# Layer-norm statistics moved from bn_stats/bn_aggr on Vector to accumulator outputs split between the Vector and Scalar engines

A Trainium2 kernel in raw Bass, reviewed for correctness before it was run.

## The reference

~~~python
import numpy as np
import jax
import jax.numpy as jnp
def _softmax(x, axis=-1):
    return jax.nn.softmax(x, axis=axis)
def _gelu(x):
    return jax.nn.gelu(x, approximate=True)
def _silu(x):
    return jax.nn.silu(x)
def _sigmoid(x):
    return jax.nn.sigmoid(x)
def _layernorm(x, axis=-1, eps=1e-05):
    m = jnp.mean(x, axis=axis, keepdims=True)
    v = jnp.var(x, axis=axis, keepdims=True)
    return (x - m) / jnp.sqrt(v + eps)
def _scatter_add(tgt, idx, src, axis=0):
    return tgt.at[idx].add(src)
def _segment_sum(src, seg, n):
    return jax.ops.segment_sum(src, seg, n)
kernel_name = 'mk_gnn_resnorm_d1_gnn_r8_53576c'
def setup_inputs(seed: int=0):
    np.random.seed(seed)
    _w = jnp.asarray
    def _rec_inputs():
        import jax
        import jax.numpy as jnp
        _gk = jax.random.key(seed)
        x = -0.0003713 + 1 * jax.random.normal(jax.random.fold_in(_gk, 1), (6250, 128), jnp.float32)
        src = jax.random.randint(jax.random.fold_in(_gk, 2), (200000,), 0, 6250, jnp.int32)
        dst = jnp.minimum((6250 * jax.random.uniform(jax.random.fold_in(_gk, 3), (200000,)) ** 2.0).astype(jnp.int32), 49999)
        _o = jnp.argsort(dst, stable=True)
        src = src[_o]
        dst = dst[_o]
        edge_attr_128 = 2.93046e-05 + 1.00006 * jax.random.normal(jax.random.fold_in(_gk, 12), (200000, 128), jnp.float32)
        return (x, src, dst, edge_attr_128)
    x, src, dst, edge_attr_128 = _rec_inputs()
    def _L0_gnn_setup():
        import jax, jax.numpy as jnp
        import numpy as np
        N = 12500
        E = 80000
        V_IN = 128
        U_IN = 64
        HID = 128
        B = 128
        key = jax.random.key(seed)
        ks = jax.random.split(key, 9)
        x = jax.random.normal(ks[0], (N, V_IN), dtype=jnp.float32)
        edge_index = jax.random.randint(ks[1], (2, E), 0, N, dtype=jnp.int64)
        edge_attr = jax.random.normal(ks[2], (E, HID), dtype=jnp.float32)
        u = jax.random.normal(ks[3], (B, U_IN), dtype=jnp.float32)
        batch = jnp.sort(jax.random.randint(ks[4], (N,), 0, B, dtype=jnp.int64))
        fan_in1 = V_IN + HID + U_IN
        W1 = jax.random.normal(ks[5], (fan_in1, HID), dtype=jnp.float32) / np.sqrt(fan_in1)
        b1 = jnp.zeros((HID,), dtype=jnp.float32)
        W2 = jax.random.normal(ks[6], (HID, HID), dtype=jnp.float32) / np.sqrt(HID)
        b2 = jnp.zeros((HID,), dtype=jnp.float32)
        return {'x': x, 'edge_index': edge_index, 'edge_attr': edge_attr, 'u': u, 'batch': batch, 'W1': W1, 'b1': b1, 'W2': W2, 'b2': b2}
    _L0_gnn_all = _L0_gnn_setup()
    _L0_gnn_in = {k: v for k, v in _L0_gnn_all.items() if k in ('u', 'W1', 'b1', 'W2', 'b2')}
    del _L0_gnn_all
    return {'x': x, 'src': src, 'dst': dst, 'edge_attr_128': edge_attr_128, 'L0_gnn_u': _L0_gnn_in['u'], 'L0_gnn_W1': _L0_gnn_in['W1'], 'L0_gnn_b1': _L0_gnn_in['b1'], 'L0_gnn_W2': _L0_gnn_in['W2'], 'L0_gnn_b2': _L0_gnn_in['b2']}
def reference(x, src, dst, edge_attr_128, L0_gnn_u, L0_gnn_W1, L0_gnn_b1, L0_gnn_W2, L0_gnn_b2):
    import jax
    import jax.numpy as jnp
    def _L0_gnn_ref(x, edge_index, edge_attr, u, batch, W1, b1, W2, b2):
        import jax, jax.numpy as jnp
        import numpy as np
        N = 12500
        E = 80000
        V_IN = 128
        U_IN = 64
        HID = 128
        B = 128
        col = edge_index[1]
        agg = jax.ops.segment_sum(edge_attr, col, num_segments=x.shape[0])
        h = jnp.concatenate([x, agg, u[batch]], axis=1)
        h = jax.nn.relu(h @ W1 + b1)
        return h @ W2 + b2
    edge_index = jnp.stack([src, dst])
    batch0 = jnp.zeros((6250,), jnp.int32)
    x = _layernorm(x + _L0_gnn_ref(x, edge_index, edge_attr_128, L0_gnn_u, batch0, L0_gnn_W1, L0_gnn_b1, L0_gnn_W2, L0_gnn_b2), axis=-1)
    return x
_drawn_inputs = setup_inputs
def setup_inputs(seed=0):
    import zlib
    import numpy as np
    out = dict(_drawn_inputs(seed))
    spreads = {'L0_gnn_b1': (0.0, 0.1), 'L0_gnn_b2': (0.0, 0.1)}
    factors = {}
    for name, (base, spread) in spreads.items():
        noise = np.random.default_rng([zlib.crc32(name.encode()), seed]).standard_normal(out[name].shape)
        drawn = base * np.exp(spread * noise) if base else spread * noise
        out[name] = jnp.asarray(drawn.astype(out[name].dtype))
    for name, factor in factors.items():
        out[name] = (out[name] * factor).astype(out[name].dtype)
    return out
~~~

## The kernel before

This version passed the check below.

~~~python
import concourse.bass as bass
from concourse import mybir
from contextlib import ExitStack
F32 = mybir.dt.float32
I32 = mybir.dt.int32
ALU = mybir.AluOpType
ACT = mybir.ActivationFunctionType
AX = mybir.AxisListType
P = 128
EPS = 1e-5
RUN = 2
WIN = RUN * P
SPAN = 32
TILES = P // SPAN
COLS = 96
GROUPS = 2
WINS = GROUPS * TILES
STEP = WINS * WIN
SLOTS = 8
PAD = 1 << 20
def residual_gnn_layer(nc, x, dst, edge_attr, u, w1, b1, w2, b2, out):
    nodes, feats = x.shape
    edges = edge_attr.shape[0]
    ufeats = u.shape[1]
    full = edges // STEP
    steps = full + 1
    rest = edges - full * STEP
    rest_wins = rest // WIN
    rest_parts = (rest - rest_wins * WIN) // RUN
    assert feats == P and steps <= P and rest and rest % RUN == 0 and PAD > nodes
    rounds = full // SLOTS
    assert full == rounds * SLOTS + 1
    sweeps = -(-nodes // SPAN)
    pair = 2 * P
    blocks = nodes // pair
    last_parts = (nodes - blocks * pair) // 2
    assert nodes == blocks * pair + 2 * last_parts and last_parts
    early = blocks // rounds
    assert early * rounds == blocks and early <= SLOTS // 2
    width = nodes + COLS + SPAN
    edge_full = edge_attr[0:full * STEP, :].rearrange("(s w p r) f -> s p w (r f)", w=WINS, p=P, r=RUN)
    edge_rest = edge_attr[full * STEP:full * STEP + rest_wins * WIN, :].rearrange("(w p r) f -> p w (r f)", p=P, r=RUN)
    edge_last = edge_attr[full * STEP + rest_wins * WIN:edges, :].rearrange("(p r) f -> p (r f)", r=RUN)
    x_full = x[0:blocks * pair, :].rearrange("(b p r) f -> p b (r f)", p=P, r=2)
    x_last = x[blocks * pair:nodes, :].rearrange("(p r) f -> p (r f)", r=2)
    out_full = out[0:blocks * pair, :].rearrange("(b p r) f -> p b (r f)", p=P, r=2)
    out_last = out[blocks * pair:nodes, :].rearrange("(p r) f -> p (r f)", r=2)
    ctx = ExitStack()
    with ctx:
        def sb(name, shape, dt=F32):
            return ctx.enter_context(nc.sbuf_tensor(name, shape, dt))
        def pb(name, shape):
            return ctx.enter_context(nc.psum_tensor(name, shape, F32))
        def sem(name):
            return ctx.enter_context(nc.semaphore(name))
        slots = sb("slots", [P, SLOTS, WINS, RUN * feats])
        tail = sb("tail", [P, WINS, RUN * feats])
        dst_int = sb("dst_int", [steps, WINS, WIN], I32)
        dst_f = sb("dst_f", [steps, WINS, WIN])
        dst_real = sb("dst_real", [steps, WINS, WIN])
        low = sb("low", [steps, WINS])
        high = sb("high", [steps, WINS])
        group_low = sb("group_low", [steps, GROUPS])
        group_high = sb("group_high", [steps, GROUPS])
        bad = sb("bad", [steps, 4, WINS])
        bad_count = sb("bad_count", [steps, 1])
        good = sb("good", [P, 1])
        offset = sb("offset", [steps, WINS])
        row_src = sb("row_src", [steps, GROUPS, TILES, SPAN])
        flag = sb("flag", [1, 1], I32)
        bases = sb("bases", [1, GROUPS, steps], I32)
        edge_node = sb("edge_node", [P, steps, WINS * RUN])
        row_node = sb("row_node", [P, steps, GROUPS])
        iota_int = sb("iota_int", [P, P], I32)
        iota = sb("iota", [P, P])
        iota_span = sb("iota_span", [P, SPAN])
        ident = sb("ident", [P, P])
        ones = sb("ones", [P, P])
        hot = [sb(f"hot{i}", [P, WINS * RUN, SPAN]) for i in range(2)]
        row_hot = [sb(f"row_hot{i}", [P, GROUPS, COLS]) for i in range(2)]
        rows = [sb(f"rows{i}", [P, GROUPS, feats]) for i in range(2)]
        agg_t = sb("agg_t", [P, width])
        x_sb = sb("x_sb", [P, blocks + 1, pair])
        x_t = sb("x_t", [P, blocks + 1, pair])
        w1x = sb("w1x", [P, feats])
        w1a = sb("w1a", [P, feats])
        w1u = sb("w1u", [ufeats, feats])
        w2_sb = sb("w2_sb", [P, feats])
        u_col = sb("u_col", [ufeats, 1])
        b1_col = sb("b1_col", [P, 1])
        bias = sb("bias", [P, 1])
        b2_row = sb("b2_row", [1, feats])
        b2_all = sb("b2_all", [P, feats])
        z = x_sb[:, :, :].rearrange("p b (r f) -> p b r f", r=2)
        hid = [sb(f"hid{i}", [P, pair]) for i in range(2)]
        stats = sb("stats", [P, 2, 2, 6])
        moments = sb("moments", [P, blocks + 1, 2, 2])
        var_eps = sb("var_eps", [P, blocks + 1, 2])
        minus_half = sb("minus_half", [P, 2])
        rstd = sb("rstd", [P, blocks + 1, 2])
        shift = sb("shift", [P, blocks + 1, 2])
        rows_ps = [pb(f"rows_ps{i}", [P, GROUPS, 256]) for i in range(2)]
        cols_ps = [pb(f"cols_ps{i}", [P, GROUPS, 256]) for i in range(2)]
        t_ps = [pb(f"t_ps{i}", [P, 4, P]) for i in range(2)]
        hid_ps = pb("hid_ps", [P, 512])
        y_ps = pb("y_ps", [P, 2, 256])
        edges_in = [sem(f"edges_in{j}") for j in range(SLOTS)]
        tail_zero = sem("tail_zero")
        tail_in = sem("tail_in")
        dst_pad = sem("dst_pad")
        dst_in = sem("dst_in")
        x_in = sem("x_in")
        w_in = sem("w_in")
        iota_made = sem("iota_made")
        ident_made = sem("ident_made")
        ones_made = sem("ones_made")
        agg_zero = sem("agg_zero")
        prep = sem("prep")
        bad_counted = sem("bad_counted")
        bad_summed = sem("bad_summed")
        flag_made = sem("flag_made")
        local_made = sem("local_made")
        row_src_made = sem("row_src_made")
        ids_turned = sem("ids_turned")
        ids_copied = sem("ids_copied")
        bases_turned = sem("bases_turned")
        bases_made = sem("bases_made")
        u_done = sem("u_done")
        bias_made = sem("bias_made")
        b2_spread = sem("b2_spread")
        b2_made = sem("b2_made")
        hot_made = sem("hot_made")
        row_hot_made = sem("row_hot_made")
        level1_done = sem("level1_done")
        rows_copied = sem("rows_copied")
        level2_done = sem("level2_done")
        added0 = sem("added0")
        added1 = sem("added1")
        x_turned = sem("x_turned")
        x_copied = sem("x_copied")
        x_plus_b2 = sem("x_plus_b2")
        hid_done = sem("hid_done")
        hid_made = sem("hid_made")
        y_done = sem("y_done")
        z_made = sem("z_made")
        stats_made = sem("stats_made")
        moments_made = sem("moments_made")
        eps_added = sem("eps_added")
        half_made = sem("half_made")
        rstd_made = sem("rstd_made")
        shift_made = sem("shift_made")
        normed = sem("normed")
        out_stored = sem("out_stored")
        block = ctx.enter_context(nc.Block())
        def block_parts(b):
            return P if b < blocks else last_parts
        def more_sweeps(eng, sweep):
            eng.wait_ge(flag_made, 1)
            enough = eng.value_load(flag[0:1, 0:1], min_val=0, max_val=1)
            with eng.If(enough < 1):
                with eng.Fori(1, sweeps) as k:
                    sweep(k)
        def fills(j):
            return rounds + (1 if j == 0 else 0)
        @block.sync
        def _(sp):
            def load(j, s):
                sp.dma_start(slots[:, j, :, :], edge_full[s]).then_inc(edges_in[j], 16)
            def sweep(k):
                if not isinstance(k, int):
                    sp.wait_ge(level1_done, k * steps)
                for j in range(SLOTS):
                    load(j, j)
                with sp.Fori(0, rounds - 1) as r:
                    for j in range(SLOTS):
                        sp.wait_ge(level1_done, r * SLOTS + (j + 1) + k * steps)
                        load(j, (r + 1) * SLOTS + j)
                sp.wait_ge(level1_done, k * steps + (full - SLOTS))
                load(0, full - 1)
            sp.wait_ge(dst_pad, 1)
            sp.dma_start(dst_int[0:full, :, :], dst[0:full * STEP].rearrange("(s w e) -> s w e", w=WINS, e=WIN)).then_inc(dst_in, 16)
            sp.dma_start(dst_int[full:steps, :, :].rearrange("s w e -> s (w e)")[:, 0:rest],
                         dst[full * STEP:edges].rearrange("(s e) -> s e", s=1)).then_inc(dst_in, 16)
            sweep(0)
            sp.wait_ge(tail_zero, 1)
            if rest_wins:
                sp.dma_start(tail[:, 0:rest_wins, :], edge_rest).then_inc(tail_in, 16)
            if rest_parts:
                sp.dma_start(tail[0:rest_parts, rest_wins, :], edge_last).then_inc(tail_in, 16)
            more_sweeps(sp, sweep)
        tail_loads = 16 * (bool(rest_wins) + bool(rest_parts))
        @block.gpsimd
        def _(pool):
            nc.gpsimd.memset(dst_int[:, :, :], PAD).then_inc(dst_pad, 1)
            nc.gpsimd.iota(iota_int[:, :], [[1, P]], base=0, channel_multiplier=0).then_inc(iota_made, 1)
            nc.gpsimd.memset(ones[:, :], 1.0).then_inc(ones_made, 1)
            pool.wait_ge(ones_made, 1)
            nc.gpsimd.affine_select(out=ident[:, :], in_=ones[:, :], compare_op=ALU.is_equal, fill=0.0,
                                    base=0, pattern=[[-1, P]], channel_multiplier=1).then_inc(ident_made, 1)
            nc.gpsimd.memset(agg_t[:, :], 0.0).then_inc(agg_zero, 1)
            nc.gpsimd.memset(tail[:, :, :], 0.0).then_inc(tail_zero, 1)
            nc.gpsimd.memset(minus_half[:, :], -0.5).then_inc(half_made, 1)
            pool.wait_ge(x_in, 32)
            pool.wait_ge(b2_made, 1)
            def add_b2(b):
                n = P if not isinstance(b, int) else block_parts(b)
                pool.wait_ge(x_turned, b + 1)
                xv = x_sb[0:n, bass.ds(b, 1), :].rearrange("p o (r f) -> p (o r) f", r=2)
                nc.gpsimd.tensor_tensor(xv, xv, b2_all[0:n, :].unsqueeze(1).broadcast_to([n, 2, feats]),
                                        ALU.add).then_inc(x_plus_b2, 1)
            with pool.Fori(0, blocks) as b:
                add_b2(b)
            add_b2(blocks)
            for b in range(1):
                pool.wait_ge(eps_added, 1)
                nc.gpsimd.tensor_tensor(rstd[:, :, :], var_eps[:, :, :],
                                        minus_half[:, 0:1].unsqueeze(1).broadcast_to([P, blocks + 1, 2]),
                                        ALU.pow).then_inc(rstd_made, 1)
        @block.scalar
        def _(act):
            act.dma_start(w1x[:, :], w1[0:feats, :]).then_inc(w_in, 16)
            act.dma_start(w1a[:, :], w1[feats:2 * feats, :]).then_inc(w_in, 16)
            act.dma_start(w1u[:, :], w1[2 * feats:2 * feats + ufeats, :]).then_inc(w_in, 16)
            act.dma_start(w2_sb[:, :], w2).then_inc(w_in, 16)
            act.dma_start(u_col[:, :], u[0:1, :].rearrange("a c -> c a")).then_inc(w_in, 16)
            act.dma_start(b1_col[:, :], b1.rearrange("(c a) -> c a", a=1)).then_inc(w_in, 16)
            act.dma_start(b2_row[:, :], b2.rearrange("(a c) -> a c", a=1)).then_inc(w_in, 16)
            act.dma_start(x_sb[:, 0:blocks, :], x_full).then_inc(x_in, 16)
            act.dma_start(x_sb[0:last_parts, blocks, :], x_last).then_inc(x_in, 16)
            act.wait_ge(u_done, 1)
            nc.scalar.activation(bias[:, :], hid_ps[:, 0:1], ACT.Identity, bias=b1_col[:, :]).then_inc(bias_made, 1)
            act.wait_ge(b2_spread, 1)
            nc.scalar.activation(b2_all[:, :], y_ps[:, 0, 0:feats], ACT.Copy).then_inc(b2_made, 1)
            def copy_rows(i, s, k):
                act.wait_ge(level1_done, k * steps + (s + 1))
                if not (isinstance(s, int) and isinstance(k, int) and s < 2):
                    act.wait_ge(level2_done, k * steps + (s - 1))
                nc.scalar.activation(rows[i][:, :, :], rows_ps[i][:, :, 0:feats], ACT.Copy).then_inc(rows_copied, 1)
            def copy_x(b):
                act.wait_ge(x_turned, b + 1)
                n = P if not isinstance(b, int) else block_parts(b)
                o = x_t[:, bass.ds(b, 1), 0:2 * n].rearrange("f o (p r) -> f (o r) p", r=2)
                nc.scalar.activation(o, hid_ps[:, 0:2 * n].rearrange("f (r p) -> f r p", r=2), ACT.Copy).then_inc(x_copied, 1)
            def sweep(k):
                first = isinstance(k, int)
                for i in range(2):
                    copy_rows(i, i, k)
                    if first and i == 1:
                        pass
                for i in range(2, SLOTS):
                    copy_rows(i % 2, i, k)
                    if first and i % 4 == 1 and (i - 1) // 4 - 1 < 0:
                        pass
                with act.Fori(1, rounds) as r:
                    for j in range(SLOTS):
                        copy_rows(j % 2, r * SLOTS + j, k)
                copy_rows((full - 1) % 2, full - 1, k)
                copy_rows(full % 2, full, k)
            act.wait_ge(bias_made, 1)
            with act.Fori(0, blocks) as b:
                copy_x(b)
            copy_x(blocks)
            sweep(0)
            more_sweeps(act, sweep)
            def relu(b):
                i = 0
                act.wait_ge(hid_done, b + 1)
                n = P if not isinstance(b, int) else block_parts(b)
                act.wait_ge(y_done, b)
                nc.scalar.activation(hid[i][:, 0:2 * n], hid_ps[:, 0:2 * n], ACT.Relu, bias=bias[:, :]).then_inc(hid_made, 1)
            with act.Fori(0, blocks) as b:
                relu(b)
            relu(blocks)
            def normalise(b):
                n = P if not isinstance(b, int) else block_parts(b)
                for r in range(2):
                    last = nc.scalar.activation(z[0:n, bass.ds(b, 1), r, :], z[0:n, bass.ds(b, 1), r, :], ACT.Identity,
                                                scale=rstd[0:n, bass.ds(b, 1), r], bias=shift[0:n, bass.ds(b, 1), r])
                last.then_inc(normed, 1)
            act.wait_ge(rstd_made, 1)
            act.wait_ge(shift_made, 1)
            with act.Fori(0, blocks) as b:
                normalise(b)
                act.wait_ge(normed, b + 1)
                act.dma_start(out_full[:, bass.ds(b, 1), :], z[:, bass.ds(b, 1), :, :].rearrange("p o r f -> p o (r f)")).then_inc(out_stored, 16)
            normalise(blocks)
            act.wait_ge(normed, blocks + 1)
            act.dma_start(out_last, z[0:last_parts, blocks, :, :].rearrange("p r f -> p (r f)")).then_inc(out_stored, 16)
            act.wait_ge(out_stored, 16 * (blocks + 1))
        @block.vector
        def _(dve):
            V = nc.vector
            count = [0]
            def then(ins):
                count[0] += 1
                ins.then_inc(prep, 1)
                dve.wait_ge(prep, count[0])
            dve.wait_ge(iota_made, 1)
            V.tensor_copy(iota[:, :], iota_int[:, :]).then_inc(iota_made, 1)
            V.tensor_copy(iota_span[:, :], iota_int[:, 0:SPAN]).then_inc(iota_made, 1)
            dve.wait_ge(iota_made, 3)
            dve.wait_ge(dst_in, 32)
            then(V.tensor_copy(dst_f[:, :, :], dst_int[:, :, :]))
            V.tensor_reduce(low[:, :], dst_f[:, :, :], AX.X, ALU.min)
            then(V.scalar_tensor_tensor(dst_real[:, :, :], dst_f[:, :, :], float(PAD), dst_f[:, :, :], ALU.is_lt, ALU.mult))
            then(V.tensor_reduce(high[:, :], dst_real[:, :, :], AX.X, ALU.max))
            then(V.tensor_scalar(bad[:, 0, :], low[:, :], 0.0, None, ALU.is_lt))
            then(V.tensor_scalar(low[:, :], low[:, :], float(nodes - 1), None, ALU.min))
            V.tensor_reduce(group_low[:, :], low[:, :].rearrange("s (g t) -> s g t", g=GROUPS), AX.X, ALU.min)
            V.tensor_reduce(group_high[:, :], high[:, :].rearrange("s (g t) -> s g t", g=GROUPS), AX.X, ALU.max)
            V.tensor_scalar(bad[:, 1, :], high[:, :], float(nodes), None, ALU.is_ge)
            then(V.tensor_tensor(bad[:, 2, :], high[:, :], low[:, :], ALU.subtract))
            V.tensor_scalar(bad[:, 2, :], bad[:, 2, :], float(SPAN), None, ALU.is_ge)
            V.memset(bad[:, 3, :], 0.0)
            then(V.tensor_tensor(group_high[:, :], group_high[:, :], group_low[:, :], ALU.subtract))
            then(V.tensor_scalar(bad[:, 3, 0:GROUPS], group_high[:, :], float(COLS), None, ALU.is_ge))
            V.tensor_reduce(bad_count[:, :], bad[:, :, :], AX.XY, ALU.add).then_inc(bad_counted, 1)
            dve.wait_ge(bad_summed, 1)
            then(V.tensor_scalar(good[:, :], t_ps[0][:, 0, 0:1], 0.0, None, ALU.is_equal))
            V.tensor_copy(flag[:, :], good[0:1, :]).then_inc(flag_made, 1)
            V.tensor_scalar(low[:, :], low[:, :], good[0:steps, :], None, ALU.mult)
            then(V.tensor_scalar(group_low[:, :], group_low[:, :], good[0:steps, :], None, ALU.mult))
            V.tensor_tensor(offset[:, :].rearrange("s (g t) -> s g t", g=GROUPS), low[:, :].rearrange("s (g t) -> s g t", g=GROUPS),
                            group_low[:, :].unsqueeze(2).broadcast_to([steps, GROUPS, TILES]), ALU.subtract)
            then(V.tensor_tensor(dst_real[:, :, :], dst_f[:, :, :], low[:, :].unsqueeze(2).broadcast_to([steps, WINS, WIN]), ALU.subtract))
            V.tensor_tensor(row_src[:, :, :, :].rearrange("s g t j -> s (g t) j"),
                            offset[:, :].unsqueeze(2).broadcast_to([steps, WINS, SPAN]),
                            iota[0:steps, 0:SPAN].unsqueeze(1).broadcast_to([steps, WINS, SPAN]), ALU.add).then_inc(local_made, 1)
            for q in range(WINS * RUN // 4):
                dve.wait_ge(ids_turned, q + 1)
                V.tensor_copy(edge_node[:, :, 4 * q:4 * q + 4].rearrange("p s c -> p c s"), t_ps[q % 2][:, :, 0:steps]).then_inc(ids_copied, 1)
            dve.wait_ge(bases_turned, 1)
            V.tensor_copy(row_node[:, :, :].rearrange("p s g -> p g s"), t_ps[0][:, 0:GROUPS, 0:steps])
            V.tensor_copy(bases[:, :, :], t_ps[1][0:1, 0:GROUPS, 0:steps]).then_inc(bases_made, 1)
            dve.wait_ge(bases_made, 1)
            dve.wait_ge(agg_zero, 1)
            def make_hot(i, s, k):
                known = isinstance(s, int) and isinstance(k, int)
                if not (known and s < 2):
                    dve.wait_ge(level1_done, k * steps + (s - 1))
                V.tensor_tensor(hot[i][:, :, :],
                                edge_node[:, bass.ds(s, 1), :].rearrange("p o c -> p (o c)").unsqueeze(2).broadcast_to([P, WINS * RUN, SPAN]),
                                iota_span[:, :].unsqueeze(1).broadcast_to([P, WINS * RUN, SPAN]), ALU.is_equal).then_inc(hot_made, 1)
                if not (known and s < 2):
                    dve.wait_ge(level2_done, k * steps + (s - 1))
                V.tensor_tensor(row_hot[i][:, :, :],
                                row_node[:, bass.ds(s, 1), :].rearrange("p o g -> p (o g)").unsqueeze(2).broadcast_to([P, GROUPS, COLS]),
                                iota[:, 0:COLS].unsqueeze(1).broadcast_to([P, GROUPS, COLS]), ALU.is_equal).then_inc(row_hot_made, 1)
            def add_cols(i, s, k):
                dve.wait_ge(level2_done, k * steps + (s + 1))
                known = isinstance(s, int) and isinstance(k, int)
                for g, (mine, other) in enumerate(((added0, added1), (added1, added0))):
                    if isinstance(k, int):
                        base = dve.value_load(bases[0:1, g, bass.ds(s, 1)], min_val=0, max_val=nodes - 1)
                    else:
                        base = k * SPAN
                    at = agg_t[:, bass.ds(base, COLS)]
                    if not (known and s == 0 and g == 0):
                        dve.wait_ge(other, k * steps + (s + g))
                    V.tensor_tensor(at, at, cols_ps[i][:, g, 0:COLS], ALU.add).then_inc(mine, 1)
            def sweep(k):
                if not isinstance(k, int):
                    dve.wait_ge(hot_made, k * steps)
                    V.tensor_scalar(iota_span[:, :], iota_span[:, :], float(SPAN), None, ALU.add).then_inc(iota_made, 1)
                    dve.wait_ge(iota_made, k + 3)
                make_hot(0, 0, k)
                make_hot(1, 1, k)
                add_cols(0, 0, k)
                for j in range(1, SLOTS):
                    make_hot((j + 1) % 2, j + 1, k)
                    add_cols(j % 2, j, k)
                with dve.Fori(1, rounds) as r:
                    for j in range(SLOTS):
                        make_hot((j + 1) % 2, r * SLOTS + (j + 1), k)
                        add_cols(j % 2, r * SLOTS + j, k)
                make_hot(full % 2, full, k)
                add_cols((full - 1) % 2, full - 1, k)
                add_cols(full % 2, full, k)
            sweep(0)
            more_sweeps(dve, sweep)
            def residual(b):
                n = P if not isinstance(b, int) else block_parts(b)
                dve.wait_ge(y_done, b + 1)
                dve.wait_ge(x_plus_b2, b + 1)
                zb = z[0:n, bass.ds(b, 1), :, :].rearrange("p o r f -> p (o r) f")
                V.tensor_tensor(zb, y_ps[0:n, :, 0:feats], x_sb[0:n, bass.ds(b, 1), :].rearrange("p o (r f) -> p (o r) f", r=2),
                                ALU.add).then_inc(z_made, 1)
                dve.wait_ge(z_made, b + 1)
                for r in range(2):
                    last = V.bn_stats(stats[0:n, 0, r, :], z[0:n, bass.ds(b, 1), r, :].rearrange("p o f -> p (o f)"))
                last.then_inc(stats_made, 1)
                dve.wait_ge(stats_made, b + 1)
                for r in range(2):
                    last = V.bn_aggr(moments[0:n, bass.ds(b, 1), r, :].rearrange("p o f -> p (o f)"), stats[0:n, 0, r, :])
                last.then_inc(moments_made, 1)
                dve.wait_ge(moments_made, b + 1)
            then(V.memset(moments[:, blocks, :, :], 1.0))
            with dve.Fori(0, blocks) as b:
                residual(b)
            residual(blocks)
            V.tensor_scalar(var_eps[:, :, :], moments[:, :, :, 1], EPS, None, ALU.add).then_inc(eps_added, 1)
            dve.wait_ge(rstd_made, 1)
            V.scalar_tensor_tensor(shift[:, :, :], moments[:, :, :, 0], -1.0, rstd[:, :, :], ALU.mult, ALU.mult).then_inc(shift_made, 1)
        @block.tensor
        def _(pe):
            T = nc.tensor
            pe.wait_ge(w_in, 16 * 7)
            T.matmul(hid_ps[:, 0:1], w1u[:, :], u_col[:, :], start=True, stop=True).then_inc(u_done, 1)
            pe.wait_ge(ones_made, 1)
            T.matmul(y_ps[:, 0, 0:feats], ones[0:1, :], b2_row[:, :], start=True, stop=True).then_inc(b2_spread, 1)
            pe.wait_ge(x_in, 32)
            pe.wait_ge(ident_made, 1)
            pe.wait_ge(bias_made, 1)
            def turn_x(b):
                n = P if not isinstance(b, int) else block_parts(b)
                pe.wait_ge(x_copied, b)
                for r in range(2):
                    last = T.transpose(hid_ps[:, r * n:(r + 1) * n], x_sb[0:n, b, r * feats:(r + 1) * feats], ident[0:n, 0:n])
                last.then_inc(x_turned, 1)
            for b in range(blocks + 1):
                turn_x(b)
            pe.wait_ge(bad_counted, 1)
            T.matmul(t_ps[0][:, 0, 0:1], ones[0:steps, :], bad_count[:, :], start=True, stop=True).then_inc(bad_summed, 1)
            pe.wait_ge(local_made, 1)
            for q in range(WINS * RUN // 4):
                if q >= 2:
                    pe.wait_ge(ids_copied, q - 1)
                for c in range(4):
                    w, r = divmod(4 * q + c, RUN)
                    last = T.transpose(t_ps[q % 2][:, c, 0:steps], dst_real[:, w, r:WIN:RUN], ident[0:steps, 0:steps])
                last.then_inc(ids_turned, 1)
            pe.wait_ge(ids_copied, WINS * RUN // 4)
            for g in range(GROUPS):
                T.transpose(t_ps[0][:, g, 0:steps], row_src[:, g, :, :].rearrange("s t j -> s (t j)"), ident[0:steps, 0:steps])
                last = T.transpose(t_ps[1][0:1, g, 0:steps], group_low[:, g:g + 1], ident[0:steps, 0:steps])
            last.then_inc(bases_turned, 1)
            def level1(j, i, s, k, arrived):
                pe.wait_ge(*arrived)
                pe.wait_ge(hot_made, k * steps + (s + 1))
                if not (isinstance(s, int) and isinstance(k, int) and s < 2):
                    pe.wait_ge(rows_copied, k * steps + (s - 1))
                src = tail if j is None else slots[:, j]
                for g in range(GROUPS):
                    for e in range(RUN):
                        for t in range(TILES):
                            w = g * TILES + t
                            last = T.matmul(rows_ps[i][t * SPAN:(t + 1) * SPAN, g, 0:feats], hot[i][:, w * RUN + e, :],
                                            src[:, w, e * feats:(e + 1) * feats], start=(e == 0), stop=(e == RUN - 1),
                                            tile_position=(0, t * SPAN))
                last.then_inc(level1_done, 1)
            def level2(i, s, k):
                pe.wait_ge(rows_copied, k * steps + (s + 1))
                pe.wait_ge(row_hot_made, k * steps + (s + 1))
                if not (isinstance(s, int) and isinstance(k, int) and s < 2):
                    pe.wait_ge(added1, k * steps + (s - 1))
                for g in range(GROUPS):
                    last = T.matmul(cols_ps[i][:, g, 0:COLS], rows[i][:, g, :], row_hot[i][:, g, :], start=True, stop=True)
                last.then_inc(level2_done, 1)
            def sweep(k):
                def arrived(j, r):
                    return edges_in[j], 16 * (k * fills(j) + (r + 1))
                level1(0, 0, 0, k, arrived(0, 0))
                for j in range(1, SLOTS):
                    level1(j, j % 2, j, k, arrived(j, 0))
                    level2((j - 1) % 2, j - 1, k)
                with pe.Fori(1, rounds) as r:
                    for j in range(SLOTS):
                        level1(j, j % 2, r * SLOTS + j, k, arrived(j, r))
                        level2((j - 1) % 2, r * SLOTS + (j - 1), k)
                level1(0, (full - 1) % 2, full - 1, k, arrived(0, rounds))
                level2((full - 2) % 2, full - 2, k)
                level1(None, full % 2, full, k, (tail_in, tail_loads))
                level2((full - 1) % 2, full - 1, k)
                level2(full % 2, full, k)
            pe.wait_ge(x_copied, blocks + 1)
            sweep(0)
            more_sweeps(pe, sweep)
            def products(b):
                n = P if not isinstance(b, int) else block_parts(b)
                pe.wait_ge(hid_made, b)
                T.matmul(hid_ps[:, 0:2 * n], w1x[:, :], x_t[:, bass.ds(b, 1), 0:2 * n].rearrange("f o n -> f (o n)"), start=True, stop=False)
                T.matmul(hid_ps[:, 0:2 * n], w1a[:, :], agg_t[:, bass.ds(b * pair, 2 * n)], start=False, stop=True).then_inc(hid_done, 1)
                pe.wait_ge(hid_made, b + 1)
                pe.wait_ge(z_made, b)
                for r in range(2):
                    last = T.matmul(y_ps[0:n, r, 0:feats], hid[0][:, r:2 * n:2], w2_sb[:, :], start=True, stop=True)
                last.then_inc(y_done, 1)
            pe.wait_ge(added1, steps)
            with pe.Fori(0, blocks) as b:
                products(b)
            products(blocks)
_USED = ["x", "dst", "edge_attr_128", "L0_gnn_u", "L0_gnn_W1", "L0_gnn_b1", "L0_gnn_W2", "L0_gnn_b2"]
def kernel(**inputs):
    import numpy as np
    import concourse.bacc as bacc
    from concourse.bass_utils import run_bass_kernel_spmd
    nc = bacc.Bacc("TRN2", target_bir_lowering=False, num_devices=1)
    arrays, args = {}, []
    for name in _USED:
        a = np.ascontiguousarray(inputs[name])
        arrays[f"in_{name}"] = a
        args.append(nc.dram_tensor(f"in_{name}", a.shape, mybir.dt.from_np(a.dtype), kind="ExternalInput").ap())
    shape = np.asarray(inputs["x"]).shape
    args.append(nc.dram_tensor("out_0", shape, F32, kind="ExternalOutput").ap())
    residual_gnn_layer(nc, *args)
    done = run_bass_kernel_spmd(nc, [arrays], core_ids=[0])
    return done.results[0]["out_0"]
~~~

## The change

The change takes the layer-norm moments out of four separate Vector instructions per block. The residual add becomes a `scalar_tensor_tensor` whose accumulator output gives each row's sum in `total`, and a small `tensor_scalar` turns that into `neg_mean`. The Scalar engine, otherwise idle between ReLUs, then runs a `Square` activation with `neg_mean` as bias and collects the centred sum of squares in `squares`. `var_eps`, rstd and shift are still formed once for all blocks after the loop.

~~~diff
--- before.py
+++ after.py
@@ -92,10 +92,12 @@
         b2_row = sb("b2_row", [1, feats])
         b2_all = sb("b2_all", [P, feats])
         z = x_sb[:, :, :].rearrange("p b (r f) -> p b r f", r=2)
         hid = [sb(f"hid{i}", [P, pair]) for i in range(2)]
-        stats = sb("stats", [P, 2, 2, 6])
-        moments = sb("moments", [P, blocks + 1, 2, 2])
+        total = sb("total", [P, blocks + 1, 2])
+        neg_mean = sb("neg_mean", [P, blocks + 1, 2])
+        squares = sb("squares", [P, blocks + 1, 2])
+        scratch = sb("scratch", [P, 2, feats])
         var_eps = sb("var_eps", [P, blocks + 1, 2])
         minus_half = sb("minus_half", [P, 2])
         rstd = sb("rstd", [P, blocks + 1, 2])
         shift = sb("shift", [P, blocks + 1, 2])
@@ -142,10 +144,11 @@
         hid_done = sem("hid_done")
         hid_made = sem("hid_made")
         y_done = sem("y_done")
         z_made = sem("z_made")
-        stats_made = sem("stats_made")
-        moments_made = sem("moments_made")
+        stats_clear = sem("stats_clear")
+        mean_made = sem("mean_made")
+        squares_made = sem("squares_made")
         eps_added = sem("eps_added")
         half_made = sem("half_made")
         rstd_made = sem("rstd_made")
         shift_made = sem("shift_made")
@@ -267,11 +270,22 @@
                 act.wait_ge(hid_done, b + 1)
                 n = P if not isinstance(b, int) else block_parts(b)
                 act.wait_ge(y_done, b)
                 nc.scalar.activation(hid[i][:, 0:2 * n], hid_ps[:, 0:2 * n], ACT.Relu, bias=bias[:, :]).then_inc(hid_made, 1)
+            def square(b):
+                n = P if not isinstance(b, int) else block_parts(b)
+                act.wait_ge(mean_made, b + 1)
+                act.wait_ge(squares_made, b)
+                for r in range(2):
+                    last = nc.scalar.activation(scratch[0:n, r, :], z[0:n, bass.ds(b, 1), r, :].rearrange("p o f -> p (o f)"), ACT.Square,
+                                                bias=neg_mean[0:n, bass.ds(b, 1), r], accum_out=squares[0:n, bass.ds(b, 1), r])
+                last.then_inc(squares_made, 1)
+            act.wait_ge(stats_clear, 1)
             with act.Fori(0, blocks) as b:
                 relu(b)
+                square(b)
             relu(blocks)
+            square(blocks)
             def normalise(b):
                 n = P if not isinstance(b, int) else block_parts(b)
                 for r in range(2):
                     last = nc.scalar.activation(z[0:n, bass.ds(b, 1), r, :], z[0:n, bass.ds(b, 1), r, :], ACT.Identity,
@@ -381,27 +395,26 @@
             def residual(b):
                 n = P if not isinstance(b, int) else block_parts(b)
                 dve.wait_ge(y_done, b + 1)
                 dve.wait_ge(x_plus_b2, b + 1)
-                zb = z[0:n, bass.ds(b, 1), :, :].rearrange("p o r f -> p (o r) f")
-                V.tensor_tensor(zb, y_ps[0:n, :, 0:feats], x_sb[0:n, bass.ds(b, 1), :].rearrange("p o (r f) -> p (o r) f", r=2),
-                                ALU.add).then_inc(z_made, 1)
+                for r in range(2):
+                    last = V.scalar_tensor_tensor(z[0:n, bass.ds(b, 1), r, :].rearrange("p o f -> p (o f)"), y_ps[0:n, r, 0:feats], 1.0,
+                                                  z[0:n, bass.ds(b, 1), r, :].rearrange("p o f -> p (o f)"), ALU.mult, ALU.add,
+                                                  accum_out=total[0:n, bass.ds(b, 1), r])
+                last.then_inc(z_made, 1)
                 dve.wait_ge(z_made, b + 1)
-                for r in range(2):
-                    last = V.bn_stats(stats[0:n, 0, r, :], z[0:n, bass.ds(b, 1), r, :].rearrange("p o f -> p (o f)"))
-                last.then_inc(stats_made, 1)
-                dve.wait_ge(stats_made, b + 1)
-                for r in range(2):
-                    last = V.bn_aggr(moments[0:n, bass.ds(b, 1), r, :].rearrange("p o f -> p (o f)"), stats[0:n, 0, r, :])
-                last.then_inc(moments_made, 1)
-                dve.wait_ge(moments_made, b + 1)
-            then(V.memset(moments[:, blocks, :, :], 1.0))
+                V.tensor_scalar(neg_mean[0:n, bass.ds(b, 1), :], total[0:n, bass.ds(b, 1), :], -1.0 / feats, None, ALU.mult).then_inc(mean_made, 1)
+            V.memset(squares[:, blocks, :], 1.0)
+            then(V.memset(neg_mean[:, blocks, :], 0.0))
+            V.memset(total[:, blocks, :], 0.0).then_inc(stats_clear, 1)
+            dve.wait_ge(stats_clear, 1)
             with dve.Fori(0, blocks) as b:
                 residual(b)
             residual(blocks)
-            V.tensor_scalar(var_eps[:, :, :], moments[:, :, :, 1], EPS, None, ALU.add).then_inc(eps_added, 1)
+            dve.wait_ge(squares_made, blocks + 1)
+            V.tensor_scalar(var_eps[:, :, :], squares[:, :, :], 1.0 / feats, EPS, ALU.mult, ALU.add).then_inc(eps_added, 1)
             dve.wait_ge(rstd_made, 1)
-            V.scalar_tensor_tensor(shift[:, :, :], moments[:, :, :, 0], -1.0, rstd[:, :, :], ALU.mult, ALU.mult).then_inc(shift_made, 1)
+            V.tensor_tensor(shift[:, :, :], neg_mean[:, :, :], rstd[:, :, :], ALU.mult).then_inc(shift_made, 1)
         @block.tensor
         def _(pe):
             T = nc.tensor
             pe.wait_ge(w_in, 16 * 7)
~~~

## The check

The check is the build for the chip, then a run in the instruction-level simulator with its race detector on. The run must end, and the outputs must be finite and agree with the reference within bounds. The ways it can end:

A. it passes
B. a data race: two accesses to the same memory (SBUF, PSUM or DRAM) that nothing orders, a PSUM bank conflict among them
C. a semaphore race: a wait that different increments can meet, or an increment or clear that is not ordered with a wait and can change what the wait sees
D. deadlock or hang: instructions wait on each other for ever, whether the build finds the cycle, the simulator stops, or the run times out
E. NaN or inf turns up in an output or on the way
F. wrong values: finite, but they differ from the reference by more than the check allows
G. a read of memory that was never written or still holds another tile's data, or an access out of bounds
H. the build refuses the kernel: no space, an operand or instruction that the hardware rules do not allow, or a check of the builder such as low-precision accumulation
I. the chip stops the program with an error

## The review, before the run

Sizes used below: nodes 6250, `pair` 256, `blocks` 24, `last_parts` 53. The last phase therefore makes 25 block trips.

**Progress of the new cycle.** ACT runs `relu(b)` and then `square(b)`.
- `square(b)` waits for `mean_made` ≥ b+1. That needs `z_made` b+1, then `y_done` b+1, then `hid_made` b+1, which `relu(b)` has already posted.
- PE's `products(b+1)` can refill `hid_ps` once `hid_made` is b+1. Its second half waits for `relu(b+1)`, which follows `square(b)`. No edge runs backwards.
- `stats_clear` is posted once by Vector before its loop and waited on by ACT after its own sweeps. Vector's path to that point does not depend on this ACT phase.

**Counts.** `mean_made` and `squares_made` each receive one increment per block, 25 in all. `dve.wait_ge(squares_made, blocks + 1)` asks for 25. Each of the three new semaphores has one incrementing engine. The `z_made` increment sits on the second instruction of the pair, and PE waits for `z_made` ≥ b before it rewrites `y_ps`.

**`z`.**
- Pool's bias add is ordered by `x_plus_b2`.
- The in-place `scalar_tensor_tensor` reads and writes identical addresses, and the two r halves are disjoint.
- ACT's squares read after `mean_made`, which follows Vector's own wait on `z_made`.
- `normalise` overwrites `z` only after `rstd_made`. That is behind `eps_added`, which is behind all 25 `squares_made`.

**`total`.** It is written by the accumulator outputs and read after `dve.wait_ge(z_made, b + 1)`. The r=0 write has no increment of its own and relies on in-order completion within the engine. The earlier passing version relied on the same thing for its `bn_stats` pairs.

**`neg_mean`.** The last block's memset goes through `then(...)`, so the later write to partitions 0–52 is ordered. The final read in `shift` comes after `squares_made` reached 25, which implies every `mean_made`.

**`squares`.** The memset to 1.0 precedes the `stats_clear` increment on Vector, with a `prep` wait between. ACT waits for `stats_clear` before any accumulator write.

**`scratch`.** It is indexed by r and reused each trip under `act.wait_ge(squares_made, b)`. Nobody reads it.

**Uninitialised reads.** `var_eps` and `shift` read all 128 partitions of 25 blocks. Partitions 53–127 of block 24 hold 1.0 and 0.0 from the memsets; every other element is produced by a block trip. `total` beyond partition 52 of the last block is never consumed.

**PSUM.** `y_ps` and `hid_ps` each fill one bank. PE may write `hid_ps` while Vector reads `y_ps`, but these are different banks. Each new Vector instruction has only one PSUM input, which the Trainium skill's "PSUM — Partial Sum Buffer" page allows.

**Shapes and rules.** `squares[0:n, bass.ds(b, 1), r]` and the `total` and `neg_mean` slices are [n, 1], the form that `rstd` and `shift` already use in `normalise`. Inputs and outputs are [n, 128] fp32. All SBUF operands start at partition 0. The ACT loop's register-addressed operands are comparable in number to those in `normalise`.

**Space.** Net growth is about 1.1 KB per partition on roughly 200 KB. The "SBUF — State Buffer" page gives about 208 KiB usable. Semaphores stay below the 256 on the core, of which some are reserved.

**Numerics.** The mean is total/128. The variance is the centred sum of squares times 1/128, plus EPS, which matches `jnp.var`. It avoids the cancellation of E[z²]−mean². `neg_mean * rstd` has the same sign as the old `-1 * mean * rstd`.

**Least trusted place.** The two `accum_out` operands deserve the least trust. The code needs each instruction to overwrite its destination with a fresh add-reduction, and needs the increment to cover the accumulator write. If the destination were added to, blocks 0–23 would start from unwritten memory and block 24's `squares` from 1.0. The skill's "ScalarE activation tables: per-element evaluation and per-set limits" page describes a sum along the free dimension into the engine's own accumulator, not into memory. For `scalar_tensor_tensor` the natural reduction is add too. The memsets of `squares` and `neg_mean` are explained by the unused partitions alone.

Chances: A 84%, B 3%, C 1%, D 1%, E 2%, F 4%, G 2%, H 3%, I 0%.

Forecast: A

## The result

The version passed the check.

## An earlier try

An earlier version of this change failed with a data race:

~~~text
RaceCondition: Single-core race (core 0)
WRITE(scratch) without proper synchronization with prior op WRITE(scratch) which is Activation instruction #136, but this WRITE is only synchronized with Activation instructions through #135.
Prior Instruction I-624 : ACT Activation out=[dt.float32@scratch_set:[[128, 128], [1, 128]], dt.float32@squares_set:R[Activation_tmp_622][[50, 128], [2, 1]]] in=[dt.float32@x_sb_set:R[Activation_tmp_614][[6400, 128], [1, 128]], dt.float32@neg_mean_set:R[Activation_tmp_620][[50, 128], [2, 1]], 1, 0] func=ActivationFunctionType.Square 
Current Instruction I-639 : ACT Activation out=[dt.float32@scratch_set:[[128, 128], [1, 128]], dt.float32@squares_set:R[Activation_tmp_637][[50, 128], [2, 1]]] in=[dt.float32@x_sb_set:R[Activation_tmp_629][[6400, 128], [1, 128]], dt.float32@neg_mean_set:R[Activation_tmp_635][[50, 128], [2, 1]], 1, 0] func=ActivationFunctionType.Square  update:S[squares_made]++1
~~~

From that version to this one:

~~~diff
--- before.py
+++ after.py
@@ -96,7 +96,7 @@
         total = sb("total", [P, blocks + 1, 2])
         neg_mean = sb("neg_mean", [P, blocks + 1, 2])
         squares = sb("squares", [P, blocks + 1, 2])
-        scratch = sb("scratch", [P, feats])
+        scratch = sb("scratch", [P, 2, feats])
         var_eps = sb("var_eps", [P, blocks + 1, 2])
         minus_half = sb("minus_half", [P, 2])
         rstd = sb("rstd", [P, blocks + 1, 2])
@@ -274,8 +274,9 @@
             def square(b):
                 n = P if not isinstance(b, int) else block_parts(b)
                 act.wait_ge(mean_made, b + 1)
+                act.wait_ge(squares_made, b)
                 for r in range(2):
-                    last = nc.scalar.activation(scratch[0:n, :], z[0:n, bass.ds(b, 1), r, :].rearrange("p o f -> p (o f)"), ACT.Square,
+                    last = nc.scalar.activation(scratch[0:n, r, :], z[0:n, bass.ds(b, 1), r, :].rearrange("p o f -> p (o f)"), ACT.Square,
                                                 bias=neg_mean[0:n, bass.ds(b, 1), r], accum_out=squares[0:n, bass.ds(b, 1), r])
                 last.then_inc(squares_made, 1)
             act.wait_ge(stats_clear, 1)
~~~

## Which parts matter

Each of these was run through the same check:

- the change without its part at lines 271 to 274 (from `with act.Fori(0, blocks) as b:`) of the kernel before: deadlocked ("DeadlockException: Deadlock detected! / simulate(): machine quiescent with 8 timeline(s) still parked — deadlock: /   core 0 I-1957: parked on SemWait { wait: SyncWait { sync_type: semaphore, id: 148, ant_name: Some("squares_made"), wait_mode: sem_ge_imm, wait_value: Some(25), wait_reg: None }, receive_overhead_ns: 7 }")

## Why

**`scratch`, where the earlier try failed.** That try had one `[P, feats]` buffer for both values of r. The prior write in the report, I-624, carries no update. The current write, I-639, carries `update:S[squares_made]++1`. In `square(b)` only the r=1 instruction gets `last.then_inc(squares_made, 1)`, so the pair is r=0 followed by r=1 with nothing between them. The result in `scratch` is never read, but two unordered writes are still a race, and issue order on one engine did not count as ordering. `scratch = sb("scratch", [P, 2, feats])` with `scratch[0:n, r, :]` makes the two ranges disjoint.

**`scratch` across trips.** `act.wait_ge(squares_made, b)` orders trip b after both writes of trip b−1. The increment sits on the r=1 instruction. The report counts synchronisation as a prefix ("through #135"), so reaching r=1 also covers r=0.

The evidence does not settle whether this wait was needed. `act.wait_ge(mean_made, b + 1)` already leads back through `z_made`, `y_done` and `hid_made` to `relu(b)`, which stands after `square(b-1)` in ACT's code. The split and the wait arrived together, and neither was run alone.

**Progress.**
- On Vector, the order is `residual(blocks)`, then `dve.wait_ge(squares_made, blocks + 1)`, then the `var_eps` instruction that posts `eps_added`.
- On ACT, the `square` calls stand before `act.wait_ge(rstd_made, 1)`.
- On Pool, `rstd_made` is posted after its wait on `eps_added`.

So ACT has all the squares behind it before it waits for `rstd_made`, which depends on them. Inside the loop, `act.wait_ge(squares_made, b)` asks only for squares of earlier trips. The run without the part at lines 271 to 274 parks a wait on `squares_made` for 25 and reports a deadlock. Vector's wait is the one that asks for 25: with no squares run, nothing posts the semaphore. 24 loop trips and one tail call supply exactly 25. Dropping only the tail call `square(blocks)` would leave 24 and the same wait unmet (not run).

**`total` and `neg_mean`.** `dve.wait_ge(z_made, b + 1)` stands between the accumulating instructions and the `tensor_scalar` that reads `total`. ACT reads `neg_mean` only after `mean_made`. Without the `z_made` wait, Vector would read `total` with nothing ordering it after the write (not run).

**Unwritten rows.** Block 24 has 53 live partitions, but `var_eps` and `shift` read all 128. `V.memset(squares[:, blocks, :], 1.0)` and `then(V.memset(neg_mean[:, blocks, :], 0.0))` fill the rest. The increment of `stats_clear` comes after them, and ACT waits for it before its first accumulator write. Leaving out either memset would make the final instructions read unwritten memory (not run).

**Accumulator semantics.** For blocks 0 to 23, nothing writes `total` or `squares` before the accumulating instructions. The simulator fills unwritten memory with NaN, so adding onto the destination could not have given finite output. The passing run therefore shows both kinds of instruction replacing their destination in the simulator. Agreement with the reference supports an add reduction on both engines, because a wrong sum would change the mean or the variance.

**`z`.** It is rewritten in `normalise` only after `rstd_made`, which is behind all 25 increments of `squares_made`. The squares have therefore finished reading it.

## On a chip

The simulator pass leaves open whether, on a chip, the increment attached to an instruction with `accum_out` also covers the accumulator's write, on which `z_made` and `squares_made` both depend. This rests on how the code uses those semaphores; no chip run is shown.

## The review in hindsight

The forecast was right. The step that decided it was the `scratch` entry: "It is indexed by r and reused each trip under `act.wait_ge(squares_made, b)`." These are the two things the earlier try lacked, and the race report names that buffer.

The entry lists the two protections without separating them. The index by r removes the reported race inside one trip. The wait only orders one trip against the next, where a path through `mean_made` back to `relu(b)` already exists.

The count of 25 for `squares_made` was also right, and the deadlock run shows the same number in the parked wait.

The doubt about `accum_out` was reasonable and was worked out correctly: adding to the destination would have started from unwritten memory in blocks 0 to 23. The pass closes that doubt for the simulator.

## What to carry to other kernels

When an instruction is used only for its accumulator output, treat its discarded main output as a real write. Two such instructions on one engine, aimed at one scratch range with no wait or explicit drain that orders the second after the first, are a race, as the earlier try showed. When a final wait counts one increment per block, count the tail call as well as the loop trips.
